# A change to a kernel

A Trainium2 kernel in raw Bass. Each change is traced through the code before it is run; then its result is given, and at the end why.

## The inputs

From the reference program:

~~~python
kernel_name = 'mk_perceiver_d4_seqx_r2_40ef1f'
~~~

The reference program's inputs, by name, type and shape:

~~~text
x: float32 [8, 64, 512]
ctx_1024: float32 [8, 512, 512]
mask_BxSxS2_ff0: float32 [8, 64, 512]
L0_xattn_Wq: float32 [512, 512]
L0_xattn_bq: float32 [512]
L0_xattn_Wk: float32 [512, 512]
L0_xattn_bk: float32 [512]
L0_xattn_Wv: float32 [512, 512]
L0_xattn_bv: float32 [512]
L0_xattn_Wo: float32 [512, 512]
L0_xattn_bo: float32 [512]
L0_attn_w_qkv: float32 [1536, 512]
L0_attn_w_proj: float32 [512, 512]
L0_ffn_ln_scale: float32 [512]
L0_ffn_ln_bias: float32 [512]
L0_ffn_gate_w: float32 [8, 512]
L0_ffn_Wg: float32 [8, 512, 1024]
L0_ffn_Wu: float32 [8, 512, 1024]
L0_ffn_Wd: float32 [8, 1024, 512]
L0_ffn_sWg: float32 [512, 1024]
L0_ffn_sWu: float32 [512, 1024]
L0_ffn_sWd: float32 [1024, 512]
L1_xattn_Wq: float32 [512, 512]
L1_xattn_Wk: float32 [512, 512]
L1_xattn_Wv: float32 [512, 512]
L1_xattn_Wo: float32 [512, 512]
L1_xattn_pre_g: float32 [512]
L1_xattn_pre_b: float32 [512]
L1_xattn_ln_g: float32 [512]
L1_xattn_ln_b: float32 [512]
L1_attn_in_proj_W: float32 [4096, 512]
L1_attn_in_proj_b: float32 [4096]
L1_attn_conv_w: float32 [1024, 4]
L1_attn_conv_b: float32 [1024]
L1_attn_dyn_W: float32 [96, 1024]
L1_attn_dyn_b: float32 [96]
L1_attn_dt_c: float32 [32]
L1_attn_selB_W: float32 [64, 1024]
L1_attn_selC_W: float32 [64, 1024]
L1_attn_seldt_W: float32 [32, 1024]
L1_attn_beta_W: float32 [32, 1024]
L1_attn_beta_b: float32 [32]
L1_attn_rg_W: float32 [32, 1024]
L1_attn_rg_b: float32 [32]
L1_attn_ug_W: float32 [32, 1024]
L1_attn_ug_b: float32 [32]
L1_attn_Q_W: float32 [2048, 1024]
L1_attn_out_W: float32 [512, 1024]
L1_attn_D: float32 [1024]
L1_attn_rms_w: float32 [512]
L1_attn_gn_w: float32 [1024]
L1_attn_gn_b: float32 [1024]
L1_ffn_gate_W: float32 [512, 4]
L1_ffn_gate_b: float32 [4]
L1_ffn_W1: float32 [4, 512, 512]
L1_ffn_b1: float32 [4, 512]
L1_ffn_g1: float32 [4, 512]
L1_ffn_be1: float32 [4, 512]
L1_ffn_W2: float32 [4, 512, 512]
L1_ffn_b2: float32 [4, 512]
L1_ffn_g2: float32 [4, 512]
L1_ffn_be2: float32 [4, 512]
L2_xattn_Wq: float32 [512, 512]
L2_xattn_bq: float32 [512]
L2_xattn_Wk: float32 [512, 512]
L2_xattn_bk: float32 [512]
L2_xattn_Wv: float32 [512, 512]
L2_xattn_bv: float32 [512]
L2_attn_ln1_g: float32 [2, 512]
L2_attn_ln1_b: float32 [2, 512]
L2_attn_wq: float32 [2, 512, 512]
L2_attn_bq: float32 [2, 512]
L2_attn_wk: float32 [2, 512, 512]
L2_attn_bk: float32 [2, 512]
L2_attn_wv: float32 [2, 512, 512]
L2_attn_bv: float32 [2, 512]
L2_attn_wo: float32 [2, 512, 512]
L2_attn_bo: float32 [2, 512]
L2_attn_ln2_g: float32 [2, 512]
L2_attn_ln2_b: float32 [2, 512]
L2_attn_w1: float32 [2, 512, 2048]
L2_attn_b1: float32 [2, 2048]
L2_attn_w2: float32 [2, 2048, 512]
L2_attn_b2: float32 [2, 512]
L2_attn_lnf_g: float32 [512]
L2_attn_lnf_b: float32 [512]
L2_ffn_Wg: float32 [512, 8]
L2_ffn_W1: float32 [8, 512, 2048]
L2_ffn_W2: float32 [8, 2048, 512]
L3_xattn_Wq: float32 [512, 512]
L3_xattn_bq: float32 [512]
L3_xattn_Wk: float32 [512, 512]
L3_xattn_bk: float32 [512]
L3_xattn_Wv: float32 [512, 512]
L3_xattn_bv: float32 [512]
L3_xattn_Wo: float32 [512, 512]
L3_xattn_bo: float32 [512]
L3_attn_Wq: float32 [512, 512]
L3_attn_bq: float32 [512]
L3_attn_Wk: float32 [512, 512]
L3_attn_bk: float32 [512]
L3_attn_Wv: float32 [512, 512]
L3_attn_bv: float32 [512]
L3_attn_Wo: float32 [512, 512]
L3_attn_bo: float32 [512]
L3_attn_W1: float32 [512, 2048]
L3_attn_b1: float32 [2048]
L3_attn_W2: float32 [2048, 512]
L3_attn_b2: float32 [512]
L3_attn_g1: float32 [512]
L3_attn_beta1: float32 [512]
L3_attn_g2: float32 [512]
L3_attn_beta2: float32 [512]
L3_ffn_gate_w: float32 [32, 512]
L3_ffn_gate_b: float32 [32]
L3_ffn_w1: float32 [32, 513, 2048]
L3_ffn_w2: float32 [32, 2049, 512]
~~~

## The kernel

This version passes the check below. Parts that the changes do not touch are left out, as marked.

~~~python
from contextlib import ExitStack, contextmanager
import numpy as np
import concourse.bass as bass
from concourse import mybir
F32 = mybir.dt.float32
ACT = mybir.ActivationFunctionType
ALU = mybir.AluOpType
X = mybir.AxisListType.X
P = 128
B, S, D = 8, 64, 512
N = B * S
T = N // P
C = D // P
SK = 512
KC = SK // P
# ... lines 16 to 24 left out
    def at(self, n):
        return self.sem, self.base + n
# ... lines 27 to 32 left out
class Chain:
# ... lines 34 to 41 left out
    def end(self):
        assert not self.per or self.n == self.per, (self.n, self.per)
class Machine:
# ... lines 45 to 51 left out
        self.ident = self.sb("identity", [P, P])
# ... lines 53 to 65 left out
        self.ps = ctx.enter_context(nc.psum_tensor("banks", [P, 8, 512], F32))
# ... lines 67 to 100 left out
    def block(self, *credits):
        for s in self.marks.values():
            s.base = s.made
        if credits:
            with self.nc.Block() as b:
                @b.gpsimd
                def _(pool):
                    for signal, n in credits:
# ... lines 109 to 114 stand in the diff
        @block.gpsimd
        def _(pool):
            step = Chain(pool, made)
            step(pool.memset(m.ident[:], 0.0))
            step(pool.affine_select(out=m.ident[:], in_=m.ident[:], compare_op=ALU.not_equal, fill=1.0,
# ... lines 120 to 127 left out
def start_loads(sp, ahead):
    for signal, *pairs in (ahead if isinstance(ahead, list) else [ahead] if ahead else []):
        for dst, src in pairs:
            sp.dma_start(dst, src).then_inc(*signal.up(16))
def send(block, ahead):
    if ahead:
        @block.sync
        def _(sp):
            start_loads(sp, ahead)
def normalise(m, dst, src, eps, dstT=None, scale=None, bias=None, ahead=None, vectors=None, again=None, once=None,
              by_step=False):
    summed, ready, rooted = m.sig("moments_step"), m.sig("variance_ready"), m.sig("rstd_ready")
    normed, turned = m.sig("tile_normed"), m.sig("turned")
    with m.block() as block:
        send(block, ahead)
        landed = (vectors.sem, vectors.made) if vectors else None
        def take(eng, c):
            out, bank = dstT[:, c, :], m.ps[:, c, :]
            if by_step:
                out, bank = out.rearrange("p (s b) -> p b s", b=B), bank.rearrange("p (b s) -> p b s", b=B)
            eng.wait_ge(*turned.at(c + 1))
            if eng is m.nc.scalar:
                m.nc.scalar.activation(out, bank, ACT.Identity, bias=0.0 if bias is None else bias[:, c:c + 1],
# ... lines 151 to 158 left out
        def _(dve):
# ... lines 160 to 173 left out
            for t in range(T):
                ins = dve.tensor_scalar(dst[:, t, :], src[:, t, :], m.mv[:, t, 0:1], m.rstd[:, t:t + 1],
                                        ALU.subtract, ALU.mult)
                if dstT is not None:
                    ins.then_inc(*normed.up())
# ... lines 179 to 193 left out
                pool.wait_ge(*ready.at(2))
                pool.wait_ge(*rooted.at(1))
                pool.tensor_tensor(m.rstd_once[:], m.den_once[:], m.minus_half[:], ALU.pow).then_inc(*rooted.up())
# ... lines 197 to 202 stand in the diff
                            pe.wait_ge(*normed.at(t + 1))
                        ins = pe.transpose(m.ps[:, c, t * P:(t + 1) * P], dst[:, t, c * P:(c + 1) * P], m.ident[:])
                    ins.then_inc(*turned.up())
# ... lines 206 to 211 left out
def linear_features(m, outs, kchunks=C, sent=None, ahead=None, beside=None, on_pool=None):
# ... lines 213 to 216 left out
    with m.block() as block:
        first = (sent.sem, sent.made) if sent else landed[0].at(16)
        @block.sync
        def _(sp):
# ... lines 221 to 223 left out
            start_loads(sp, ahead)
# ... lines 225 to 303 left out
class HalfNorm:
# ... lines 305 to 310 left out
        self.ready, self.rooted, self.normed = m.sig("half_var_ready"), m.sig("half_rstd_ready"), m.sig("half_normed")
        self.turned, self.taken = m.sig("half_turned"), m.sig("half_turned_taken")
# ... lines 313 to 338 left out
    def scaled(self, dve, half):
        m = self.m
        dve.wait_ge(*self.rooted.at(half + 1))
        for t in (2 * half, 2 * half + 1):
            dve.tensor_scalar(self.n[:, t, :], self.src[:, t, :], m.mv[:, t, 0:1], m.rstd2[:, t, 0:1],
                              ALU.subtract, ALU.mult).then_inc(*self.normed.up())
# ... lines 345 to 350 left out
    def turn(self, pe, half):
        m = self.m
        for c in range(C):
            for i in range(2):
                t = 2 * half + i
                if c == 0:
                    pe.wait_ge(*self.normed.at(t + 1))
# ... lines 358 to 361 left out
    def take(self, act, half):
# ... lines 363 to 365 left out
        for c in range(C):
# ... lines 367 to 369 left out
            bank = m.ps[:, self.banks[(2 * half + c // 2) % len(self.banks)], (c % 2) * 256:(c % 2) * 256 + 256]
            if self.by_step:
                out = m.yT[:, c, :].rearrange("p (s b) -> p b s", b=B)[:, 4 * half:4 * half + 4, :]
                bank = bank.rearrange("p (b s) -> p b s", b=4)
            act.activation(out, bank, ACT.Identity,
                           bias=0.0 if self.bias is None else self.bias[:, c:c + 1],
                           scale=1.0 if self.scale is None else self.scale[:, c:c + 1]).then_inc(*self.taken.up())
class HalfFeatures:
# ... lines 378 to 385 left out
    def product_of(self, pe, q):
# ... lines 387 to 389 left out
        _, w, _, _, landed = self.outs[o]
# ... lines 391 to 395 left out
        for k in range(C):
            if n == 0:
                pe.wait_ge(*self.norm.taken.at(C * half + k + 1))
# ... lines 399 to 401 left out
    def take(self, eng, q):
# ... lines 403 to 408 left out
        dst, _, bias, f, _ = self.outs[o]
        if not mine and self.norm.vectors:
            eng.wait_ge(self.norm.vectors.sem, self.norm.vectors.made)
        out, bank = dst[:, mm, 256 * half:256 * half + 256], m.ps[:, self.banks[q % len(self.banks)], 0:256]
        eng.wait_ge(*self.product.at(q + 1))
        if mine:
            eng.activation(out, bank, f, bias=0.0 if bias is None else bias[:, mm:mm + 1]).then_inc(*self.taken_a.up())
        elif bias is None:
            eng.tensor_copy(out, bank).then_inc(*self.taken_v.up())
        else:
            eng.tensor_scalar(out, bank, bias[:, mm:mm + 1], None, ALU.add).then_inc(*self.taken_v.up())
def tokens_then_features(m, dst, srcT, w, kchunks, brow, add, there, norm, outs=None, also=None, ahead=None,
# ... lines 421 to 425 left out
    with m.block() as block:
        @block.sync
        def _(sp):
            start_loads(sp, ahead)
# ... lines 430 to 434 left out
        def _(pe):
# ... lines 436 to 462 left out
                norm.turn(pe, 0)
            if feats:
# ... lines 465 to 470 stand in the diff
                for q in range(EARLY, 2 * feats.G):
                    feats.product_of(pe, q)
# ... lines 473 to 510 left out
def norm_then_features(m, norm, outs, ahead=None, on_pool=None):
    step_s = m.sig("norm_step")
    feats = HalfFeatures(m, outs, norm, (6, 7, 0, 1), share=True)
    with m.block() as block:
# ... lines 515 to 520 stand in the diff
                feats.product_of(pe, q)
        @block.scalar
        def _(act):
# ... lines 524 to 562 left out
def cross_attention(m, oT, qT, hd, scale, wkb, wvb, ctxT, kbias=None, vcol=None, mask=None, clip=None, knorm=None,
                    ahead=None, inside=None, head=None):
    J = D // hd // 2
# ... lines 566 to 574 left out
    projected, k_taken, v_taken, q_spread = s("kv_projected"), s("k_taken"), s("v_taken"), s("q_spread")
# ... lines 576 to 582 left out
    split = not knorm
    PROD = 14
    wmixed, mixed, multiplied, copied = s("weights_mixed"), s("ctx_mixed"), s("quarters_product"), s("quarters_copied")
    offset, joined, pstep = s("quarters_offset"), s("quarters_joined"), s("mix_step")
# ... lines 587 to 590 left out
    with m.local(inside=inside, kT=[P, 2, C, SK], v=[P, 2, KC, D], qs=[P, 2, C, S],
                 pr=[P, R, SK], prT=[P, RP, KC, P], sc=[P, 2, SK if pre else 1], col=[P, 2, J, 4],
                 extra=[P, max(few, 1), SK if few else 1], extraT=[P, C if knorm else 1, SK if knorm else 1],
                 wsum=[P, 2, 5, 2, MIX if split else 1], csum=[P, 2, 3, 2, MIX if split else 1],
                 part=[P, 3, 2, MIX if split else 1], bsum=[P, 2]) as \
            (kT, v, qs, pr, prT, sc, col, extra, extraT, wsum, csum, part, bsum), \
            m.block((o_taken, 1), (turned_taken, TBN), *([(multiplied, 1), (joined, 4)] if split else [])) as block:
        ps = m.ps
# ... lines 599 to 605 left out
        def halves(bank):
            return ps[:, bank, :].rearrange("p (r n) -> p r n", r=2)
        def run(eng, body, per=0, steps=vstep):
            with repeat(eng, B // 2 - 1) as i:
# ... lines 610 to 612 left out
                if per:
                    step.end()
# ... lines 615 to 618 left out
        def _(sp):
            if head:
                start_loads(sp, head_loads[:2])
            if knorm:
                sp.dma_start(extra[:], m.d["ctx"][0]).then_inc(*tok_landed.up(16))
            if head:
                start_loads(sp, head_loads[2:])
# ... lines 626 to 635 stand in the diff
            if mask is not None:
                load_mask(0, 0)
            def body(b, par, last, _):
                if mask is not None and not (last and par == 1):
                    sp.wait_ge(*max_ready.at(J * b + 1))
                    load_mask(b + 1, 1 - par)
                if not last:
                    sp.wait_ge(*(multiplied.at(PROD * b + 1) if split else projected.at(UN * b + UN)))
                    sp.dma_start(ctxT[:, par], m.d["ctxT"][b + 2]).then_inc(*ctx_landed[par].up(16))
                    if knorm:
                        sp.wait_ge(*k_turned.at(C * b + 2 * C))
                        sp.dma_start(extra[:], m.d["ctx"][b + 2]).then_inc(*tok_landed.up(16))
            if split:
# ... lines 649 to 651 left out
        def _(pool):
# ... lines 653 to 662 left out
            def offsets(b, par, kind, step):
# ... lines 664 to 668 left out
                for i in range(2):
                    pool.wait_ge(*joined.at(done + i + 1))
# ... lines 671 to 693 left out
        def _(pe):
            def unit(b, par, u, first=False):
# ... lines 696 to 699 left out
                if u < 2:
                    if not first:
                        pe.wait_ge(*v_taken.at(KC * b + u - 1))
                elif u < C + 2:
                    pe.wait_ge(*k_taken.at(C * b + u - 1))
                else:
                    pe.wait_ge(*v_taken.at(KC * b + u - C - 1))
# ... lines 707 to 715 left out
            def quarter_product(b, par, n):
# ... lines 717 to 731 left out
                else:
                    pe.wait_ge(*joined.at(8 * b + 4 * kind + (i + 3 if i < 2 else i)))
# ... lines 734 to 739 left out
            def turn_context(b, c, first=False):
                if c == 0:
                    pe.wait_ge(*kn_ready.at(b + 1))
                if not (first and c == 0):
                    pe.wait_ge(*kn_taken.at(C * b + c))
                for k in range(KC):
                    ins = pe.transpose(ps[:, 7, k * P:(k + 1) * P], extra[:, k, c * P:(c + 1) * P], m.ident[:])
                ins.then_inc(*k_turned.up())
            def await_scores(b, g, first=False):
                if not first:
                    pe.wait_ge(*exp_done.at(J * b + G * g))
                if g == 0:
                    pe.wait_ge(*q_spread.at(b + 1))
                    if split and not first:
                        pe.wait_ge(*joined.at(8 * b))
                    else:
                        pe.wait_ge(*k_taken.at(C * b + C))
            def scores(par, g):
                for r in range(G):
                    rows = slice(hd * r, hd * r + hd)
                    for half in range(2):
                        c = 2 * g + half
                        ins = pe.matmul(ps[S * half:S * half + S, 2 + r, :], qs[rows, par, c, :], kT[rows, par, c, :],
# ... lines 763 to 768 stand in the diff
                    feats.product_of(pe, q)
                    if q >= feats.G:
                        turn_context(0, q - feats.G, True)
                pe.wait_ge(*feats.taken_a.at(feats.G))
                pe.wait_ge(*feats.taken_v.at(feats.G))
            elif knorm:
                for c in range(C):
                    turn_context(0, c, True)
            pe.wait_ge(*w_landed.at(2 * here))
            for u in range(UN):
                unit(0, 0, u, True)
# ... lines 780 to 788 stand in the diff
                pe.wait_ge(*turned_taken.at(TBN + J * b + G * g + G))
                if g == 0:
                    pe.wait_ge(*(joined.at(8 * b + 4) if split else v_taken.at(KC * b + KC)))
                    pe.wait_ge(*o_taken.at(b + 1))
                for half in range(2):
                    c = 2 * g + half
                    for k in range(KC):
                        for r in range(G):
                            rows = slice(hd * r, hd * r + hd)
                            ins = pe.matmul(ps[rows, 6, c * S:(c + 1) * S], v[:, par, k, c * P + hd * r:c * P + hd * r + hd],
                                            prT[:, G * g + r, k, S * half:S * half + S],
                                            start=(k == 0), stop=(k == KC - 1))
                ins.then_inc(*attended.up())
            def body(b, par, last, _):
                end = last and par == 1
                for j in range(J):
                    n = J * b + j
                    if j + 2 == G:
                        await_scores(b, 1)
                    elif j + 2 == J and not end:
# ... lines 809 to 811 left out
                    for k in range(KC):
                        ins = pe.transpose(ps[:, TB[j % 2], k * P:(k + 1) * P], pr[:, j % R, k * P:(k + 1) * P],
                                           m.ident[:])
# ... lines 815 to 817 left out
                    elif j + 2 == J and not end:
                        scores(1 - par, 0)
                    if not end and split:
                        for n in quarters_of(j):
                            quarter_product(b, par, n)
                    elif not end:
                        for u in range(U * j, U * j + U):
                            unit(b + 1, 1 - par, u)
                            if knorm and not last and u >= C:
# ... lines 827 to 832 stand in the diff
            def spread(b, par, first=False):
                if not first:
                    act.wait_ge(*scored.at(2 * b - 1))
# ... lines 836 to 841 left out
            def copy_quarters(b, par, n):
# ... lines 843 to 846 left out
                if i == 0:
                    act.wait_ge(*joined.at(8 * b + 4 * kind + 4))
# ... lines 849 to 856 left out
            def take_context(b, c, first=False):
                act.wait_ge(*k_turned.at(C * b + c + 1))
                if c == 0 and not first:
                    act.wait_ge(*projected.at(UN * b - UN + C))
                act.activation(extraT[:, c, :], ps[:, 7, :], ACT.Identity, bias=knorm[1][:, c:c + 1],
                               scale=knorm[0][:, c:c + 1]).then_inc(*kn_taken.up())
            def power(b, par, j):
                act.wait_ge(*max_ready.at(J * b + j + 1))
# ... lines 865 to 868 left out
            def divide(b, par, j):
                act.wait_ge(*inverted.at(J * b + j + 1))
                act.activation(pr[:, j % R, :], pr[:, j % R, :], ACT.Copy, scale=col[:, par, j, 3:4])\
                   .then_inc(*scaled.up())
            if head:
                norm.take(act, 0)
                norm.take(act, 1)
                for q in range(2 * feats.G):
                    feats.take(act, q)
                    if q >= feats.G:
                        take_context(0, q - feats.G, True)
                act.wait_ge(*feats.taken_v.at(feats.G))
            elif knorm:
                for c in range(C):
                    take_context(0, c, True)
# ... lines 884 to 895 stand in the diff
                    if j == 0 and not end:
                        spread(b + 1, 1 - par)
                    if j + 2 < J:
                        power(b, par, j + 2)
                    elif not end:
                        power(b + 1, 1 - par, j + 2 - J)
                    if not end and split:
                        for n in quarters_of(j):
                            copy_quarters(b, par, n)
                    elif not end:
                        for u in range(U * j, U * j + U):
                            if u < C:
                                take_k(b + 1, 1 - par, u)
                            elif knorm and not last:
                                take_context(b + 2, u - C)
                    if j + 2 < J:
                        divide(b, par, j + 2)
                    elif not end:
                        divide(b + 1, 1 - par, j + 2 - J)
            run(act, body)
        @block.vector
        def _(dve):
            def norm_context(b, step):
                dve.wait_ge(*tok_landed.at(16 * b + 16))
                for k in range(KC):
                    ins = dve.bn_stats(m.stats[:, k, :], extra[:, k, :])
                step(ins)
                dve.memset(m.den[:], 0.0)
                for k in range(KC):
                    ins = dve.bn_aggr(m.mv[:, k, :], m.stats[:, k, :])
                step(ins)
                dve.tensor_scalar(m.den[:], m.mv[:, :, 1], 1e-5, None, ALU.add).then_inc(*var_ready.up())
                dve.wait_ge(*rooted.at(b + 1))
                for k in range(KC):
                    ins = dve.tensor_scalar(extra[:, k, :], extra[:, k, :], m.mv[:, k, 0:1], m.rstd[:, k:k + 1],
                                            ALU.subtract, ALU.mult)
                ins.then_inc(*kn_ready.up())
            def row_max(b, par, j, step, first=False):
                dve.wait_ge(*scored.at(2 * b + j // G + 1))
                src = ps[:, 2 + j % G, :]
                if pre and not first:
                    dve.wait_ge(*exp_done.at(J * b + j - 1))
# ... lines 938 to 947 left out
            def invert(b, par, j):
                dve.wait_ge(*exp_done.at(J * b + j + 1))
                dve.reciprocal(col[:, par, j, 3:4], col[:, par, j, 2:3]).then_inc(*inverted.up())
            def take_v(b, par, r):
                dve.wait_ge(*projected.at(UN * b + C + r + 1))
                dve.tensor_copy(v[:, par, r, :], ps[:, r % 2, :]).then_inc(*v_taken.up())
            def join_quarters(b, par, n):
# ... lines 955 to 964 left out
                dve.tensor_tensor(target(kind, 1 - par, keys, cols), halves(n % 2), part[:, which], ALU.add)\
                   .then_inc(*joined.up())
# ... lines 967 to 977 left out
            if knorm:
                norm_context(0, step)
# ... lines 980 to 985 stand in the diff
                row_max(0, 0, j, step, True)
# ... lines 987 to 994 stand in the diff
                    dve.wait_ge(*turned.at(J * b + j + 1))
                    dve.tensor_copy(prT[:, j % RP, :, :], ps[:, TB[j % 2], :].rearrange("p (k n) -> p k n", k=KC))\
                       .then_inc(*turned_taken.up())
                    if j + 2 < J:
                        row_max(b, par, j + 2, step)
                    elif not end:
                        row_max(b + 1, 1 - par, j + 2 - J, step)
                    if j == 0 and knorm and not last:
                        norm_context(b + 2, step)
                    if not end and split:
                        for n in quarters_of(j):
                            join_quarters(b, par, n)
                    elif not end:
# ... lines 1008 to 1010 left out
                    if j + 2 < J:
                        invert(b, par, j + 2)
                    elif not end:
                        invert(b + 1, 1 - par, j + 2 - J)
# ... lines 1015 to 1022 left out
            run(dve, body, 2 * ((2 if pre else 1) * J + (2 if knorm else 0)))
def attention(m, z, qT, kT, wv, wo, v_sent, out_sent, scale, vrow=None, orow=None, clip=None, bound=None, custom=False,
              ahead=None, inside=None, norm=None, feats=None, rope=None):
    H, hd, R, H2 = 16, 32, 4, 8
    W = hd if custom else hd + 1
    s = m.sig
    scored, scores_taken, centred, powered = s("self_scored"), s("self_scores_taken"), s("self_centred"), s("self_exp")
    v_done, v_taken, v_ready = s("self_values"), s("self_values_taken"), s("self_value_extras")
    turned, turned_taken, attended, normed = s("self_turned"), s("self_turned_taken"), s("self_attended"), s("self_normed")
    o_turned, o_taken, product, added, step_s = s("self_o_turned"), s("self_o_taken"), s("self_product"), s("self_added"), s("self_step")
    with m.local(inside=inside, sc=[P, 2, H, S], prT=[P, 2, H2, P], v=[P, B, H2, W], o=[P, 2, D], oT=[P, 2, C, P], col=[P, T, 4, H],
                 vbias=[P, H2, hd], edge=[P, S], mix=[P, D]) as (sc, prT, v, o, oT, col, vbias, edge, mix), \
            m.block() as block:
        ps = m.ps
# ... lines 1037 to 1045 left out
        def _(pool):
# ... lines 1047 to 1053 left out
            if vrow is not None:
                pool.wait_ge(v_sent.sem, v_sent.made)
                for q in range(2):
                    rows = slice(64 * q, 64 * q + 64)
                    if q or not custom:
                        pool.wait_ge(*v_ready.at(q + (0 if custom else 1)))
# ... lines 1060 to 1063 left out
        def _(pe):
# ... lines 1065 to 1083 left out
            def turn_probs(t, g):
                if g == 0:
                    pe.wait_ge(*powered.at(t + 1))
                if t == 0 and g == 0:
                    pe.wait_ge(*v_taken.at(1))
                else:
                    pe.wait_ge(*turned_taken.at(2 * t + g))
                for i in range(R):
                    pair = sc[:, t % 2, 8 * g + 2 * i:8 * g + 2 * i + 2, :].rearrange("p h n -> p (h n)")
                    ins = pe.transpose(ps[:, 4, i * P:(i + 1) * P], pair, m.ident[:])
                ins.then_inc(*turned.up())
            def attend(t):
                pe.wait_ge(*turned_taken.at(2 * t + 2))
                if t:
                    pe.wait_ge(*normed.at(t))
                else:
                    pe.wait_ge(*v_taken.at(T))
                    if not custom:
# ... lines 1102 to 1109 left out
                if custom:
                    for side in range(2):
                        for q in range(2):
                            keys = slice(64 * q, 64 * q + 64)
                            ins = pe.matmul(ps[S * side:S * side + S, 5 + q, 256:512], m.ones[keys, 0:S],
# ... lines 1115 to 1123 stand in the diff
            def project(t):
                pe.wait_ge(*o_taken.at(t + 1))
                if t == 0:
# ... lines 1127 to 1214 left out
        def _(dve):
# ... lines 1216 to 1243 left out
            def take_values(t):
# ... lines 1245 to 1247 left out
                if vrow is None:
                    dve.tensor_copy(dst, src).then_inc(*v_taken.up())
                else:
                    if t == 0:
                        dve.wait_ge(*v_ready.at(2 if custom else 3))
                    dve.tensor_tensor(dst, src, vbias[:].unsqueeze(1).to_broadcast([P, 2, H2, hd]), ALU.add)\
                       .then_inc(*v_taken.up())
# ... lines 1255 to 1264 left out
            def normalise_output(t):
# ... lines 1266 to 1269 left out
                if custom:
# ... lines 1271 to 1278 left out
                    dve.tensor_tensor(dst, part, spread(inverse), ALU.mult).then_inc(*normed.up())
# ... lines 1280 to 1284 left out
                dve.tensor_tensor(dst, raw[:, :, :, 0:hd], spread(inverse), ALU.mult).then_inc(*normed.up())
# ... lines 1286 to 1337 left out
def L0_xattn_and_attn(m):
# ... lines 1339 to 1342 left out
    with m.local(qT=[P, C, N], oT=[P, C, N], w=[P, C, D], bo=[P, D], b=[P, 3, C],
# ... lines 1344 to 1360 left out
        tokens_then_features(m, m.x, oT, w, C, bo[:], m.x, out_sent, HalfNorm(m, m.x, m.y, 1e-5),
                             [(qT, wkb, None, ACT.Identity, qk_sent), (kT, wvb, None, ACT.Identity, qk_sent)],
                             ahead=[(qk_sent, (wkb[:], d["L0_attn_w_q"]), (wvb[:], d["L0_attn_w_k"]), (bound[:], d["causal"])),
                                    (v_sent, (wv, d["L0_attn_w_v"]))], on_pool=slots_cleared)
        attention(m, m.x, qT, kT, wv, w, v_sent, out_sent, 32 ** -0.5, clip=100.0, bound=bound[:], custom=True,
                  ahead=(out_sent, (w[:], d["L0_attn_w_proj"])))
def L3_xattn(m, chunks, bo):
# ... lines 1368 to 1372 left out
    with m.local(b=[P, 3, C]) as (b,):
# ... lines 1374 to 1377 left out
        cross_attention(m, oT, qT, 32, 32 ** -0.5, wkb, wvb, ctxT, b[:, 1, :], b[:, 2, :],
                        ahead=(out_sent, (w, d["L3_xattn_Wo"])), inside=slots(7, 13))
    return oT, w, out_sent
def L0_ffn(m):
# ... lines 1382 to 1425 left out
    with m.local(ring=[P, R, C * F], gw=[P, C, E], gws=[P, 2, C, E], ln=[P, 2, C], before=[P, E, E], place=[P, E]) as \
# ... lines 1427 to 1446 left out
        with m.local(hs=[P, FC, N], xt=[P, 2, D], xT=[P, 2, C, P], sg=[P, 2, HALF], h=[P, F], hT=[P, FC, P], o=[P, 2, D],
# ... lines 1448 to 1512 left out
            def _(pe):
# ... lines 1514 to 1548 left out
                def turn_x(p):
                    pe.wait_ge(*x_landed[p % 2].at(16 * (p // 2 + 1)))
                    if p:
                        pe.wait_ge(*x_taken.at(p))
# ... lines 1553 to 1564 stand in the diff
                    pe.wait_ge(*x_taken.at(p + 1))
                    for kind, (name, signal) in enumerate((("Wg", gate_done), ("Wu", lift_done))):
                        for slot in group:
# ... lines 1568 to 1584 left out
                    for half in range(len(group)):
# ... lines 1586 to 1588 left out
                        for i in range(4):
                            c = 4 * half + i
                            ins = pe.transpose(ps[:, 4 + half, i * P:(i + 1) * P], h[:, c * P:(c + 1) * P], m.ident[:])
# ... lines 1592 to 1792 left out
def L1_xattn(m, big, rmsw, attn_loads):
# ... lines 1794 to 1796 left out
    with m.local(inside=big, qT=[P, C, N], oT=[P, C, N], w=[P, C, D], pre=[P, 2, C], ln=[P, 2, C], rows=[P, 2, D],
# ... lines 1798 to 1813 left out
        cross_attention(m, oT, qT, 64, 1.0 / temp, wkb, wvb, ctxT, clip=10000.0 * temp, inside=big[:, used:],
                        knorm=(pre[:, 0, :], pre[:, 1, :]), ahead=(out_sent, (w, d["L1_xattn_Wo"])), head=head)
        L1_xattn_output(m, oT, w, out_sent, ln, rows[:, 0, :], wvb, wkb, ctxT[:, 0], qT, rmsw, attn_loads)
def L1_xattn_output(m, oT, w, out_sent, ln, grow, rowsn, lnT, part, gelu, rmsw, attn_loads):
# ... lines 1818 to 1820 left out
    turned, taken, product, gelu_done, step_s = s("tile_turned"), s("tile_taken"), s("tile_product"), s("tile_gelu"), s("tile_step")
    with m.block() as block:
        ps = m.ps
        send(block, attn_loads)
        @block.tensor
        def _(pe):
            def turn(t):
                pe.wait_ge(*scaled.at(t + 1))
                if t >= 2:
                    pe.wait_ge(*taken.at(t - 1))
                for c in range(C):
                    ins = pe.transpose(ps[:, 4 + t % 2, c * P:(c + 1) * P], rowsn[:, t, c * P:(c + 1) * P], m.ident[:])
                ins.then_inc(*turned.up())
            def multiply(t):
                pe.wait_ge(*taken.at(t + 1))
# ... lines 1836 to 1841 left out
            for t in range(T):
                for c in range(C):
                    ins = pe.transpose(ps[:, t, c * P:(c + 1) * P], oT[:, c, t * P:(t + 1) * P], m.ident[:])
# ... lines 1845 to 1848 left out
            multiply(0)
            turn(2)
            multiply(1)
# ... lines 1852 to 1857 stand in the diff
        def _(act):
            def take(t):
                act.wait_ge(*turned.at(t + 1))
# ... lines 1861 to 1863 left out
                ins.then_inc(*taken.up())
# ... lines 1865 to 1930 left out
        ps = m.ps
# ... lines 1932 to 2086 left out
def L2_xattn_and_attn(m, first, gw, gate_sent, disp, next_loads):
# ... lines 2088 to 2092 left out
    turned, taken, attended, o_taken, step_s = s("pair_turned"), s("pair_turned_taken"), s("pair_attended"), s("pair_attended_taken"), s("pair_step")
    biased, o_turned = s("pair_bias_scored"), s("pair_output_turned")
    with m.local(qT=[P, C, N], w=[P, C, D], w2=[P, C, D], b=[P, 2, C], bv=[P, D],
# ... lines 2096 to 2106 left out
        linear_features(m, [(q2T, None, w2, qT, None, ACT.Identity)], sent=k_sent,
                        ahead=context(1) + [(vectors, (w[:], d["L2_xattn_Wv"]))])
        with m.local(pr=[P, 2, SK], prT=[P, 2, KC, P], o=[P, 2, D],
# ... lines 2110 to 2120 left out
            def _(pe):
# ... lines 2122 to 2136 left out
                def turn_probs(t):
                    pe.wait_ge(*powered.at(t + 1))
                    if t >= 2:
                        pe.wait_ge(*taken.at(t - 1))
# ... lines 2141 to 2144 left out
                def attend(t):
                    pe.wait_ge(*ctx_landed[t % 2].at(16 * (t // 2)))
                    pe.wait_ge(*taken.at(t + 1))
# ... lines 2148 to 2199 left out
            def _(dve):
# ... lines 2201 to 2207 left out
                def take_probs(t):
                    dve.wait_ge(*turned.at(t + 1))
                    dve.tensor_copy(prT[:, t % 2, :, :], ps[:, 2 + t % 2, :].rearrange("p (k n) -> p k n", k=KC))\
                       .then_inc(*taken.up())
# ... lines 2212 to 2247 left out
def L2_attn(m, n, first, over_ctx, wv, wo, xattn_bv, xattn_sent, gw, gate_sent, disp, next_loads):
# ... lines 2249 to 2255 left out
    with m.local(qkh=[P, FF // P, N], cols=[P, 2, 6, C], rows=[P, 2, 3, D], b1c=[P, 2, FF // P], bound=[P, S]) as \
# ... lines 2257 to 2262 left out
        tokens_then_features(
# ... lines 2264 to 2266 left out
            ahead=[(q_sent, *small[0][0:4], (bound[:], d["strided"]), (wq, d[names[0]("wq")]), (wk, d[names[0]("wk")])),
                   (v_sent, (wv[:], d[names[0]("wv")]), *small[0][6:9]), (small_sent[0], *small[0][4:6], small[0][9]),
                   (small_sent[1], *small[1][0:6], small[1][9])])
        for i in range(2):
            second_sent = transformer_layer(m, z, n, names[i], ACT.Gelu, q, k, qkh, up, wb, wv, wo[:], cols[:, i], rows[:, i],
                                            b1c[:, i, :], small_sent[i], v_sent, bound=bound[:])
            if i == 0:
                g = names[1]
                tokens_then_features(
# ... lines 2276 to 2278 left out
                    ahead=[(q_sent, (wq, d[g("wq")]), (wk, d[g("wk")])), (v_sent, (wv[:], d[g("wv")]), *small[1][6:9])])
# ... lines 2280 to 2288 left out
        self.before = [s.made for s in self.landed]
# ... lines 2290 to 2298 left out
def L3_attn(m, chunks, gate_loads, bo):
# ... lines 2300 to 2310 left out
    with m.local(n=[P, T, D], cols=[P, 6, C], rows=[P, 3, D], b1c=[P, 16]) as (n, cols, rows, b1c):
        small = small_loads(d, names, cols, rows, b1c[:])
        with m.local(inside=slots(7, 1), trig=[P, 2, S], perm=[P, P]) as (trig, perm):
            oT, wx, x_out_sent = L3_xattn(m, chunks, bo)
            tokens_then_features(
# ... lines 2316 to 2318 left out
                ahead=[(q_sent, *small[0:4], (wq, d[names("wq")]), (wk, d[names("wk")])),
                       (small_sent, *small[4:6], small[9], (perm, d["rope_turn"]), (trig, d["rope_trig"])),
                       (v_sent, (wv, d[names("wv")]), *small[6:9])])
        second_sent = transformer_layer(m, z, n, names, ACT.Relu, q, k, qkh, wa, wb, wv, wo, cols, rows, b1c, small_sent, v_sent,
                                        scratch=slots(0, 5), ahead=[gate_loads], rope=(perm, trig, small_sent))
        tokens_then_features(m, m.x, qkh, wb, 16, rows[:, 2, :], m.x, second_sent, HalfNorm(m, m.x, m.y, 1e-5), also=z,
                             ahead=[chunks.load(i) for i in range(12)], late=[[chunks.load(12 + i), chunks.load(16 + i)] for i in range(4)])
def L2_last_tokens(m, z, hT, w, bias, lnf, there, lnf_sent, gw, gate_sent, disp, ahead):
# ... lines 2327 to 2331 left out
    with m.local(stats=[P, T, 6], mv=[P, T, 2], den=[P, T], rstd=[P, T]) as (stats, mv, den, rstd), m.block() as block:
        ps = m.ps
        send(block, ahead)
        @block.tensor
        def _(pe):
# ... lines 2337 to 2340 left out
            def gate(half):
                pe.wait_ge(*norm.taken.at(C * half + C))
# ... lines 2343 to 2348 left out
            for t in range(T - 1):
                tokens(t)
            norm.turn(pe, 0)
# ... lines 2352 to 2357 stand in the diff
        def _(act):
            norm.take(act, 0)
            norm.take(act, 1)
# ... lines 2361 to 2402 left out
def L2_ffn(m, first, before, earlier, place, disp, w1_landed):
# ... lines 2404 to 2411 left out
    up_done, gelu_done, turned, taken = s("switch_up"), s("switch_gelu"), s("switch_turned"), s("switch_turned_taken")
    down_done, o_taken, combined = s("switch_down"), s("switch_o_taken"), s("switch_combined")
    with m.local(xT=[P, C, E, SL], cmbT=[P, PAIRS, N], second=[P, 4, C, 512], wb=[P, 2, 4, 4, D], hq=[P, 2, 512], hT=[P, 4, 512],
# ... lines 2415 to 2417 left out
        ps = m.ps
# ... lines 2419 to 2440 left out
        def _(pe):
# ... lines 2442 to 2452 left out
            def turn(p, g):
                n = 4 * p + g
                pe.wait_ge(*gelu_done.at(n + 1))
                if n:
                    pe.wait_ge(*taken.at(n))
                for i in range(4):
                    ins = pe.transpose(ps[:, 2, i * P:(i + 1) * P], hq[:, g % 2, i * P:(i + 1) * P], m.ident[:])
                ins.then_inc(*turned.up())
            def down(p, g):
                pe.wait_ge(*taken.at(4 * p + g + 1))
# ... lines 2463 to 2471 left out
            def combine(p):
                pe.wait_ge(*o_taken.at(p + 1))
                if p == 0:
                    pe.wait_ge(*c_taken.at(PAIRS))
# ... lines 2476 to 2485 stand in the diff
                    ins = pe.matmul(ps[:, t, c * P:(c + 1) * P], m.y[:, t, c * P:(c + 1) * P],
                                    disp[:, t, :, t * 16:(t + 1) * 16], start=True, stop=True)
                ins.then_inc(*gathered.up())
            for p in range(PAIRS):
                for t in range(T):
                    for i in range(2):
                        ins = pe.matmul(ps[HALF * i:HALF * i + HALF, 4 + p, t * P:(t + 1) * P], disp[:, t, 2 * p + i, :],
                                        m.ident[:], start=True, stop=True)
# ... lines 2494 to 2524 left out
        def _(dve):
# ... lines 2526 to 2561 left out
            for p in range(PAIRS):
                for g in range(4):
                    dve.wait_ge(*turned.at(4 * p + g + 1))
                    dve.tensor_copy(hT[:, g, :], ps[:, 2, :]).then_inc(*taken.up())
# ... lines 2566 to 2583 left out
def L3_ffn(m, chunks, vectors, gw, gb, b1c, b2c, fold):
# ... lines 2585 to 2598 left out
    with m.local(kept=[P, 2, S], mT=[P, C, E, B], keb=[P, groups + 1, S], b2r=[P, D], h=[P, FC, B4], mine=[P, 2, C, B4],
# ... lines 2600 to 2602 left out
        ps = m.ps
# ... lines 2604 to 2617 left out
        def _(pe):
# ... lines 2619 to 2622 left out
                                    start=(c == 0), stop=(c == C - 1))
            ins.then_inc(*scored.up())
            pe.wait_ge(*b2_repeated.at(1))
# ... lines 2626 to 2631 stand in the diff
            for t in range(T):
                for half in range(2):
                    rows = slice(64 * half, 64 * half + 64)
                    ins = pe.matmul(ps[E * t:E * t + E, 2 + half, :], keptT[rows, t, :], m.y[rows, t, :], start=True, stop=True)
            ins.then_inc(*merged.up())
            for half in range(2):
                pe.wait_ge(*(merged_a if half else merged_v).at(1))
                for c in range(C):
                    ins = pe.transpose(ps[:, 2 + half, c * P:(c + 1) * P], both[:, half, c * P:(c + 1) * P], m.ident[:])
                ins.then_inc(*m_turned.up())
            for e in range(E):
# ... lines 2643 to 2656 left out
                for n in range(4):
                    ins = pe.transpose(ps[:, 1, n * P:(n + 1) * P], hq[:, n * P:(n + 1) * P], m.ident[:])
# ... lines 2659 to 2836 left out
class Fillers:
# ... lines 2838 to 2843 left out
        self.before = [x.made for x in self.landed]
        self.done, self.taken = m.sig("filler_product"), m.sig("filler_taken")
# ... lines 2846 to 2868 left out
    def product(self, pe, x):
        f, i = self.units[x]
        job, ps, m = self.jobs[f], self.m.ps, self.m
        if i == 0:
            pe.wait_ge(self.landed[f % self.SLOTS].sem, self.target[f])
        if x >= 3:
            pe.wait_ge(self.taken.sem, self.taken0 + x - 2)
        bank = ps[:, 5 + x % 3, :]
# ... lines 2877 to 2883 left out
    def take(self, act, x):
        f, i = self.units[x]
        job, bank = self.jobs[f], self.m.ps[:, 5 + x % 3, :]
        act.wait_ge(self.done.sem, self.done0 + x + 1)
        if job[0] == "key":
            c = job[1]
            act.activation(self.pairs[:, 4 + i, c, :], bank, ACT.Identity,
                           bias=self.inb[:, 8 * (1 + i) + c:8 * (1 + i) + c + 1]).then_inc(*self.taken.up())
        else:
            act.activation(self.qv[:, job[2], job[1], :], bank, ACT.Copy).then_inc(*self.taken.up())
    def wait_taken(self, eng, x):
        eng.wait_ge(self.taken.sem, self.taken0 + x + 1)
def L1_values(m, qv, u, wv, vectors, small, sel, mean, vecs, convw, inb, fill):
    d, NC, NS = m.d, 8, small.NS
    s = m.sig
    small_sent, product, taken = s("small_sent"), s("value_product"), s("value_taken")
    convolved, activated, step_s, summed = s("convolved"), s("u_ready"), s("conv_step"), s("small_product")
    v = qv[:, 0]
    with m.block() as block:
        ps = m.ps
# ... lines 2904 to 2915 left out
        def _(pe):
            def values(n):
                if n >= 4:
                    pe.wait_ge(*taken.at(n - 3))
# ... lines 2920 to 2940 left out
        def _(act):
# ... lines 2942 to 2944 left out
            for n in range(NC):
                act.wait_ge(*product.at(n + 1))
                act.activation(v[:, n, :], ps[:, 4 + n % 4, :], ACT.Identity, bias=inb[:, n:n + 1]).then_inc(*taken.up())
# ... lines 2948 to 2951 left out
        def _(dve):
# ... lines 2953 to 2955 left out
            for c in range(NC):
                dve.wait_ge(*taken.at(c + 1))
# ... lines 2958 to 2981 left out
        ps = m.ps
# ... lines 2983 to 3149 left out
def L1_outputs(m, pairs, u, qv, quantT, sel, tmp, vecs, inb, mean, zw, fill, ow, out_sent, gw, gate_sent, loads,
# ... lines 3151 to 3154 left out
    z_done, z_taken, centred, out_ready, out_done = s("z_product"), s("z_taken"), s("group_centred"), s("out_ready"), s("out_product")
# ... lines 3156 to 3163 left out
    with m.block() as block:
        ps = m.ps
# ... lines 3166 to 3173 left out
        def _(pe):
# ... lines 3175 to 3181 left out
            def gates(n):
# ... lines 3183 to 3185 left out
                if n >= 4:
                    pe.wait_ge(*z_taken.at(n - 3))
# ... lines 3188 to 3195 left out
            def gate(half):
                pe.wait_ge(*norm.taken.at(C * half + C))
                for t in (2 * half, 2 * half + 1):
                    for c in range(C):
# ... lines 3200 to 3205 stand in the diff
                fill.product(pe, x)
                outputs(2 * i + 2)
                outputs(2 * i + 3)
            for n in range(NC):
                gates(n)
                if n in (3, NC - 1):
# ... lines 3212 to 3217 stand in the diff
                    product(c, t)
            for t in range(T):
                for c in range(FIRST, NC):
# ... lines 3221 to 3228 left out
        def _(act):
            def take_z(n):
                act.wait_ge(*z_done.at(n + 1))
                act.activation(z[:, n, :], ps[:, 4 + n % 4, :], ACT.Silu, bias=inb[:, 3 * NC + n:3 * NC + n + 1])\
                   .then_inc(*z_taken.up())
# ... lines 3234 to 3251 left out
        def _(dve):
# ... lines 3253 to 3291 left out
            for c in range(NC):
                part = y[:, c, :].rearrange("p (s b) -> p s b", b=B)
                step(dve.tensor_tensor(part, part, by_chunk(one)[:, c, :].unsqueeze(1).to_broadcast([P, S, B]), ALU.mult))
                dve.wait_ge(*z_taken.at(c + 1))
# ... lines 3296 to 3435 left out
~~~

## The check

Each version is built for the chip and then run in the instruction-level simulator with its race detector on. The run must end, and the outputs must be finite and agree with the reference within bounds. A version can fail by a data race, a semaphore race, a deadlock, NaN or inf, wrong values, a read of memory that it has not written, or a refusal by the build. The simulator fills memory that was never written with NaN and refuses most reads of bytes that still belong to an earlier tile. The race detector takes semaphore waits and drains, with what follows from them, as order. Queue order serves between TensorE's matmuls and transposes, except in the row-tile case below; on another engine it does not order a compute instruction's write after an earlier compute instruction's read, whatever the distance. It also counts as data races, when nothing orders them, two engines on one PSUM bank and 32-partition quadrant, reads included; two matmuls from different row tiles of one tiling mode into one bank and quadrant; and two Pool instructions in which different Q7 cores both read or both write the same 16 partitions, the cores being counted from each operand's start partition. A wait on an engine's compute instruction covers its earlier compute instructions. Most reads of SBUF or PSUM bytes last written under another tensor's name are refused, padding included.

## Change 1, to the kernel above

~~~diff
--- before.py
+++ after.py
@@ -109,6 +109,9 @@
                         pool.sem_inc(*signal.up(n))
         with self.nc.Block() as b:
             yield b
+def run_idle(m, pe, bank, n):
+    for _ in range(n):
+        pe.matmul(m.ps[:, bank, 0:P], m.ident[:], m.ident[:], start=True, stop=True)
 def constants(m):
     made, x_landed = m.sig("constants_made"), m.sig("x_landed")
     with m.block() as block:
@@ -197,6 +200,7 @@
         if dstT is not None:
             @block.tensor
             def _(pe):
+                run_idle(m, pe, 4, 20)
                 for c in range(C):
                     for t in range(T):
                         if c == 0:
@@ -465,6 +469,7 @@
                 for q in range(EARLY):
                     feats.product_of(pe, q)
             else:
+                run_idle(m, pe, 6, 14)
                 pe.wait_ge(*norm.taken.at(C))
             norm.turn(pe, 1)
             if feats:
@@ -515,6 +520,7 @@
         send(block, ahead)
         @block.tensor
         def _(pe):
+            run_idle(m, pe, 7, 20)
             norm.turn(pe, 0)
             norm.turn(pe, 1)
             for q in range(2 * feats.G):
@@ -626,10 +632,10 @@
             sp.dma_start(ctxT[:, 1], m.d["ctxT"][1]).then_inc(*ctx_landed[1].up(16))
             if head:
                 sp.wait_ge(*feats.product.at(2 * feats.G))
-            start_loads(sp, ahead)
             if knorm:
                 sp.wait_ge(*k_turned.at(C))
                 sp.dma_start(extra[:], m.d["ctx"][1]).then_inc(*tok_landed.up(16))
+            start_loads(sp, ahead)
             def load_mask(b, par):
                 for half in range(2):
                     sp.dma_start(extra[64 * half:64 * half + 64, par, :], mask[b]).then_inc(*mask_landed[par].up(16))
@@ -763,6 +769,7 @@
                                         start=True, stop=True)
                 ins.then_inc(*scored.up())
             if head:
+                run_idle(m, pe, 7, 20)
                 norm.turn(pe, 0)
                 norm.turn(pe, 1)
                 for q in range(2 * feats.G):
@@ -780,9 +787,8 @@
                 if u == C + 1:
                     await_scores(0, 0, True)
                     scores(0, 0)
-            if knorm:
-                for c in range(C):
-                    turn_context(1, c)
+                if knorm and u >= C:
+                    turn_context(1, u - C)
             if split:
                 pe.wait_ge(*v_taken.at(KC))
             def attend(b, par, g):
@@ -827,6 +833,9 @@
                                 turn_context(b + 2, u - C)
                     if j % G == G - 1:
                         attend(b, par, j // G)
+                    if end and j + 1 < J:
+                        pe.wait_ge(*(joined.at(8 * B - 4) if split else v_taken.at(KC * B)))
+                        run_idle(m, pe, 0, 6)
             run(pe, body)
         @block.scalar
         def _(act):
@@ -884,12 +893,14 @@
             spread(0, 0, True)
             for u in range(C):
                 take_k(0, 0, u)
+            if knorm:
+                take_context(1, 0)
+                take_context(1, 1)
             for j in range(2):
                 power(0, 0, j)
                 divide(0, 0, j)
-            if knorm:
-                for c in range(C):
-                    take_context(1, c)
+                if knorm:
+                    take_context(1, 2 + j)
             def body(b, par, last, _):
                 end = last and par == 1
                 for j in range(J):
@@ -980,6 +991,8 @@
             if head:
                 for q in range(2 * feats.G):
                     feats.take(dve, q)
+            if knorm:
+                norm_context(1, step)
             take_v(0, 0, 0)
             take_v(0, 0, 1)
             for j in range(2):
@@ -987,8 +1000,6 @@
                 invert(0, 0, j)
             take_v(0, 0, 2)
             take_v(0, 0, 3)
-            if knorm:
-                norm_context(1, step)
             def body(b, par, last, step):
                 end = last and par == 1
                 for j in range(J):
@@ -1115,9 +1126,10 @@
                                             v[keys, 2 * t + side, :, :].rearrange("p i n -> p (i n)"), start=True, stop=True)
                 ins.then_inc(*attended.up())
             def turn_output(t):
-                pe.wait_ge(*normed.at(t + 1))
                 if t:
                     pe.wait_ge(*added.at(t))
+                run_idle(m, pe, 7, ((12, 24, 8, 10) if custom else (8, 16, 0, 0))[t])
+                pe.wait_ge(*normed.at(t + 1))
                 for c in range(C):
                     ins = pe.transpose(ps[:, 7, c * P:(c + 1) * P], o[:, t % 2, c * P:(c + 1) * P], m.ident[:])
                 ins.then_inc(*o_turned.up())
@@ -1553,12 +1565,14 @@
                     for c in range(C):
                         ins = pe.transpose(ps[:, 7, c * P:(c + 1) * P], xt[:, p % 2, c * P:(c + 1) * P], m.ident[:])
                     ins.then_inc(*x_turned.up())
+                run_idle(m, pe, 7, 6)
                 pe.wait_ge(*made.at(2))
                 gate()
                 for n in range(4):
                     shared_up(n)
                     if n == 1:
                         rank()
+                run_idle(m, pe, 7, 30)
                 pe.wait_ge(*hs_ready.at(4))
                 turn_x(0)
                 for p, group in enumerate(GROUPS):
@@ -1852,6 +1866,8 @@
             turn(3)
             multiply(2)
             multiply(3)
+            pe.wait_ge(*taken.at(T))
+            run_idle(m, pe, 4, 14)
             norm.turn(pe, 0)
             norm.turn(pe, 1)
         @block.scalar
@@ -2352,6 +2368,7 @@
             tokens(T - 1)
             pe.wait_ge(gate_sent.sem, gate_sent.made)
             gate(0)
+            run_idle(m, pe, 6, 16)
             norm.turn(pe, 1)
             gate(1).then_inc(*scored.up())
         @block.scalar
@@ -2476,10 +2493,12 @@
                 for t in range(T):
                     pe.matmul(ps[:, 4 + t, :], cmbT[:, p, t * P:(t + 1) * P], o[:, p % 2, :],
                               start=(p == 0), stop=(p == PAIRS - 1)).then_inc(*combined.up())
+            run_idle(m, pe, 5, 16)
             pe.wait_ge(*chosen.at(1))
             for t in range(T):
                 ins = pe.matmul(ps[:, 1, t * E:(t + 1) * E], earlier[:], one[:, t, :], start=True, stop=True)
             ins.then_inc(*counted.up())
+            run_idle(m, pe, 5, 8)
             pe.wait_ge(*dispatched.at(1))
             for t in range(T):
                 for c in range(C):
@@ -2626,6 +2645,7 @@
             for c in range(C):
                 ins = pe.transpose(ps[:, 7, c * P:(c + 1) * P], b2r[:, c * P:(c + 1) * P], m.ident[:])
             ins.then_inc(*b2_turned.up())
+            run_idle(m, pe, 6, 8)
             pe.wait_ge(*kept_ready.at(1))
             pe.transpose(ps[:, 1, 0:P], kept[:].rearrange("p h s -> p (h s)"), m.ident[:]).then_inc(*k_turned.up())
             pe.wait_ge(*kt_taken.at(1))
@@ -3200,6 +3220,7 @@
                         ins = pe.matmul(ps[:, 7, 4 * t:4 * t + 4], m.yT[:, c, t * P:(t + 1) * P], gw[:, c, :],
                                         start=(c == 0), stop=(c == C - 1))
                 return ins
+            run_idle(m, pe, 4, 20)
             outputs(0)
             outputs(1)
             for i, x in enumerate(range(left, last)):
@@ -3212,6 +3233,8 @@
                     i = n // 4
                     pe.wait_ge(*summed.at(i + 1))
                     pe.matmul(ps[:, i, 0:CB], mean[:], one, start=True, stop=True).then_inc(*meaned.up())
+            pe.wait_ge(*z_taken.at(5))
+            run_idle(m, pe, 4, 20)
             pe.wait_ge(out_sent.sem, out_sent.made)
             for c in range(FIRST):
                 for t in range(T):
~~~

### Trace

1. Hunks in order.
   - `run_idle(m, pe, bank, n)`: n matmuls of `m.ident` by itself into columns 0:128 of one bank, `start=True`, no semaphore.
   - `normalise`: bank 4 ×20. `tokens_then_features` without feats: bank 6 ×14. `norm_then_features`: bank 7 ×20.
   - `cross_attention` SP: `start_loads(sp, ahead)` moves behind the second `extra` load. PE: bank 7 ×20 with a head; `turn_context(1, ·)` goes into the unit loop; bank 0 ×6 in the last body. ACT: `take_context(1, ·)` spread earlier. DVE: `norm_context(1)` ahead of `take_v`.
   - `attention`: `turn_output` waits `added` first, then bank 7, then `normed`.
   - `L0_ffn`: bank 7 ×6 and ×30. `L1_xattn_output`: bank 4 ×14. `L2_last_tokens`: bank 6 ×16. `L2_ffn`: bank 5 ×16 and ×8. `L3_ffn`: bank 6 ×8. `L1_outputs`: bank 4 ×20 twice, the second behind `z_taken.at(5)`.

2. Is `run_idle` legal? The operands are fp32 SBUF [128,128] and the output is 128 fp32 columns of one bank. Page "PSUM — Partial Sum Buffer" says `first_mm` clears the written-bits of the whole bank in the quadrants written, without touching the data of other columns. So each call needs a bank with no open group, no result still wanted in columns 0:128, and no unfinished reader on ACT or DVE. `m.ident` is made in `constants`, an earlier block.

3. `normalise`: the transposes write `m.ps[:, c, ...]`, c = 0..3. Bank 4 is written at the start of the tensor stream and `take` reads banks c only. Nothing meets it.

4. `norm_then_features` and the head of `cross_attention`: both calls stand first in their stream, before `norm.turn(pe, 0)`, so no reader of bank 7 exists yet in the block. Features later use (6, 7, 0, 1) in the former; TensorE queue order puts them after.

5. `tokens_then_features`, else branch: `norm.turn(pe, 0)` has gone out and ACT may be reading its banks. Could `self.banks` contain 6? Those lines are left out. The old line `pe.wait_ge(*norm.taken.at(C))` before `turn(1)` fits two banks reused by halves, and 6 and 7 are feature banks where features overlap the norm. Nothing printed shows a reader of bank 6 there. The same holds for `L2_last_tokens`, where the bank of `gate(0)` is also left out; the similar `gate` of `L1_outputs` writes bank 7.

6. `cross_attention`, knorm prologue. hd = 64, so J = 4, G = 2; UN = 8 from `take_v` waiting `UN * b + C + r + 1`.
   - SP: `k_turned.at(4)` comes from `turn_context(0, 0..3)`, which precede the units on PE. The load then raises `tok_landed` to 32. The wait covers PE's reads of `extra`. `ahead` follows, still behind the feats product wait.
   - DVE: `norm_context(1)` waits `tok_landed` 32 and `rooted.at(2)`, then raises `kn_ready` to 2. It needs no unit of PE.
   - PE u = 4: unit 4 waits `k_taken` 3, then `turn_context(1, 0)` waits `kn_ready` 2 and `kn_taken` 4, from `take_context(0, 3)`. `k_turned` becomes 5.
   - ACT: after `take_k` 0..3, `take_context(1, 0)` waits `k_turned` 5 and `projected` 4; the latter guards the overwrite of `extraT`, which the key units read. `kn_taken` 5.
   - PE u = 5: unit 5, `await_scores` on `k_taken` 4, scores, then `turn_context(1, 1)` on `kn_taken` 5; `k_turned` 6. ACT takes it; `kn_taken` 6.
   - PE u = 6: unit 6 waits `v_taken` 1. DVE gives it after `norm_context(1)`, with `projected` 5 already there. Then `turn_context(1, 2)`; `k_turned` 7.
   - PE u = 7: `v_taken` 2, then `turn_context(1, 3)` waits `kn_taken` 7. ACT first does `power(0,0,0)` and `divide(0,0,0)`: these need `max_ready` 1 and `inverted` 1. DVE reaches `row_max` after two `take_v`, with `scored` 1 raised at u = 5; `invert` follows `exp_done` 1. Then `take_context(1, 2)` has `k_turned` 7 and the cycle opens. `take_context(1, 3)` comes after `divide(0,0,1)`.

7. No cycle in step 6, provided Pool's root for b = 1 does not wait on softmax work. The Pool lines are left out; the printed code gives it only `var_ready` and `rooted` here. Bank 7 alternates PE and ACT by `k_turned`/`kn_taken` throughout.

8. DVE scratch in `norm_context(1)`: `bn_stats` rewrites `m.stats`, whose earlier reader `bn_aggr` was stepped. `bn_aggr` rewrites `m.mv` after `step(ins)`, which covers the earlier normalising reads. `m.den`'s Pool reader finished by `rooted.at(1)`. Step counts are only permuted within the prologue.

9. Last body, bank 0. Split: `(joined, 4)` credit plus 8 for each of seven bodies gives 60 = 8·8−4, the value `attend` for b = 7 also awaits. Are ACT's copies of bank 0 finished too? Details are left out, but the final products of a kind are joined by DVE into `halves(n % 2)`, and bank reuse waits on the earlier taker. Non-split: `v_taken` 32 = 4·8; unit 6, the last user of bank 0, follows the key takes. Later bodies write nothing there.

10. `attention`, t = 0: bank 7 may hold a value tile. `normed` 1 needs `attended` 1, so `attend(0)` stands earlier on PE, and it waits `v_taken.at(T)`. For t ≥ 1, `added.at(t)` needs the product of t−1, whose `project` waited `o_taken.at(t)`, so bank 7's reader is done. Both waits were already in `turn_output`; swapping them makes no cycle. The tuples have four entries for t = 0..3.

11. `L0_ffn`: the first call stands before any product. The second comes before `hs_ready.at(4)`, while `shared_up`, `gate` and `rank` results may still be read. Is one of them in bank 7? Lines 1514 to 1548 are left out; the printed bank 7 user is `turn_x`, which comes after. This stays open.

12. `L1_xattn_output`: `multiply(3)` has already waited `taken` 4, so the reader of bank 4 (t = 0, 2) is done. `L2_ffn`: `combine` is a definition; at the top level the calls precede every printed use of bank 5 (4 + p, 4 + t). `L3_ffn`: bank 6 lies beside printed banks 1, 2, 3, 7; the scoring bank is left out.

13. `L1_outputs`: the first call comes before products; fillers use 5 + x % 3, never 4. Second: bank 4 holds gates n = 0 and n = 4; `z_taken.at(5)` closes the take of n = 4. `take_z(4)` needs only `z_done` 5, already issued.

14. Weighing: no printed line shows a fault. The riskiest access visible is `turn_context(1, u - C)` against `extraT` and bank 7, closed by `act.wait_ge(*projected.at(UN * b - UN + C))` and `pe.wait_ge(*kn_taken.at(C * b + c))`. The remaining doubt is a bank conflict from an idle matmul beside unseen readers, the 30 in `L0_ffn` first. The forecast is a pass.

Verdict before the run: it passes the check (chance of passing: 80 in 100).

### Result

The version passed the check. It also gave the right result on a Trainium2 chip.

## Why change 1 passed

A near version deadlocked:

~~~text
DeadlockException: Deadlock detected!
simulate(): machine quiescent with 43 timeline(s) still parked — deadlock:
  core 0 I-1313: parked on SemWait { wait: SyncWait { sync_type: semaphore, id: 125, ant_name: Some("v_taken_27"), wait_mode: sem_ge_imm, wait_value: Some(32), wait_reg: None }, receive_overhead_ns: 29 }
  core 0 I-1756: parked on SemWait { wait: SyncWait { sync_type: semaphore, id: 128, ant_name: Some("max_ready_30"), wait_mode: sem_ge_imm, wait_value: Some(60), wait_reg: None }, receive_overhead_ns: 8 }
[cut]
~~~

From that version to this one:

~~~diff
--- before.py
+++ after.py
@@ -835,5 +835,5 @@
                         attend(b, par, j // G)
                     if end and j + 1 < J:
-                        pe.wait_ge(*v_taken.at(KC * B))
+                        pe.wait_ge(*(joined.at(8 * B - 4) if split else v_taken.at(KC * B)))
                         run_idle(m, pe, 0, 6)
             run(pe, body)
~~~

The easiest place to break is the added wait in the last body: `pe.wait_ge(*(joined.at(8 * B - 4) if split else v_taken.at(KC * B)))`. The code decides it: a wait must name a semaphore that its own path raises far enough.

With `split`, the printed takes raise `v_taken` four times, in the prologue. Later values come through `join_quarters`, which raises `joined`. The four credited in `(joined, 4)` plus 8 for each of seven contexts make 60 = 8·8−4, the value `attend` for b = 7 also awaits. Without `split`, four values for each of eight contexts make 32.

The near version waited for `v_taken` 32 on both paths. Its message shows I-1313 parked on `v_taken_27` at 32. I-1756 waits for `max_ready_30` at 60, likely ACT in `power(7, par, 3)` with J = 8 (hd 32): 8·7+3+1 = 60. That maximum comes from `row_max` in trip j = 1, after DVE waits `turned` 58. PE, parked at the end of trip j = 0, has not issued that transpose. The message does not name the engines, so this pairing is likely.

The new knorm prologue stays acyclic: `take_context(1, 2)` frees bank 7 for `turn_context(1, 3)`, and the softmax work before it needs only units already issued.

The trace in hindsight. The forecast was right. Step 9 decided it: it recounted `joined` to 60 and `v_taken` to 32 on their separate paths. It did not say that `v_taken` stops at 4 in the printed split code, which is why the choice of semaphore matters; step 14 ranked another access as the riskiest.

Step 9 is false in "joined by DVE into `halves(n % 2)`": DVE reads `halves(n % 2)` and writes `target(kind, 1 - par, keys, cols)`.

Steps 5, 7, 9, 11 and 12 rested in part on left-out lines: banks of the norm and of `gate`, the Pool order, ACT's copies, the `L0_ffn` products, the `L3_ffn` scoring bank. The pass settles for these runs that no conflict or cycle arose there; it does not show which unseen lines prevent them.

To carry over. When a wait is added to code shared by two build-time paths, count on each path the increments of the semaphore it names and check that they reach the awaited value before anything that depends on the waiting engine.
